# A change to a kernel

A Trainium2 kernel in Tile. Each change is traced through the code before it is run; then its result is given, and at the end why.

## The inputs

From the reference program:

~~~python
kernel_name = 'mk_macaron_d1_jaxref_r8_2745a8'
_drawn_inputs = setup_inputs
def setup_inputs(seed: int=0):
    np.random.seed(seed)
    _w = jnp.asarray
    def _L0_attn_setup():
        import jax, jax.numpy as jnp
        import numpy as np
        import math
        HIDDEN = 256
        NUM_HEADS = 16
        HEAD_SIZE = HIDDEN // NUM_HEADS
        BATCH = 2
        SEQ = 256
        key = jax.random.key(seed)
        k_x, k_wq, k_bq, k_wo, k_bo = jax.random.split(key, 5)
        scale_in = 1.0 / math.sqrt(HIDDEN)
        return {'x': jax.random.normal(k_x, (BATCH, SEQ, HIDDEN), dtype=jnp.float32), 'Wqkv': jax.random.normal(k_wq, (HIDDEN, 3 * HIDDEN), dtype=jnp.float32) * scale_in, 'bqkv': jax.random.normal(k_bq, (3 * HIDDEN,), dtype=jnp.float32) * 0.01, 'Wo': jax.random.normal(k_wo, (HIDDEN, HIDDEN), dtype=jnp.float32) * scale_in, 'bo': jax.random.normal(k_bo, (HIDDEN,), dtype=jnp.float32) * 0.01}
    _L0_attn_in = _L0_attn_setup()
    def _L0_ffn_setup():
        import jax, jax.numpy as jnp
        import numpy as np
        HIDDEN = 256
        N_EXPERTS = 8
        N_SHARED = 2
        TOP_K = 2
        MOE_FF = 176
        SHARED_FF = N_SHARED * MOE_FF
        SCALE = 2.5
        BATCH, SEQ = (2, 128)
        key = jax.random.key(seed)
        ks = jax.random.split(key, 8)
        s = 0.02
        return {'hidden_states': jax.random.normal(ks[0], (BATCH, SEQ, HIDDEN), jnp.float32), 'gate_w': jax.random.normal(ks[1], (N_EXPERTS, HIDDEN), jnp.float32) * s, 'shared_wg': jax.random.normal(ks[2], (SHARED_FF, HIDDEN), jnp.float32) * s, 'shared_wu': jax.random.normal(ks[3], (SHARED_FF, HIDDEN), jnp.float32) * s, 'shared_wd': jax.random.normal(ks[4], (HIDDEN, SHARED_FF), jnp.float32) * s, 'exp_wg': jax.random.normal(ks[5], (N_EXPERTS, MOE_FF, HIDDEN), jnp.float32) * s, 'exp_wu': jax.random.normal(ks[6], (N_EXPERTS, MOE_FF, HIDDEN), jnp.float32) * s, 'exp_wd': jax.random.normal(ks[7], (N_EXPERTS, HIDDEN, MOE_FF), jnp.float32) * s}
    _L0_ffn_in = _L0_ffn_setup()
    _d = {'L0_attn_x': _L0_attn_in['x'], 'L0_attn_Wqkv': _L0_attn_in['Wqkv'], 'L0_attn_bqkv': _L0_attn_in['bqkv'], 'L0_attn_Wo': _L0_attn_in['Wo'], 'L0_attn_bo': _L0_attn_in['bo'], 'L0_ffn_gate_w': _L0_ffn_in['gate_w'], 'L0_ffn_shared_wg': _L0_ffn_in['shared_wg'], 'L0_ffn_shared_wu': _L0_ffn_in['shared_wu'], 'L0_ffn_shared_wd': _L0_ffn_in['shared_wd'], 'L0_ffn_exp_wg': _L0_ffn_in['exp_wg'], 'L0_ffn_exp_wu': _L0_ffn_in['exp_wu'], 'L0_ffn_exp_wd': _L0_ffn_in['exp_wd']}
    _x0 = _d['L0_attn_x']
    _d['L0_attn_x'] = jax.random.normal(jax.random.fold_in(jax.random.key(seed), 1), (4, 512, 256), dtype=_x0.dtype)
    del _x0
    return _d
def setup_inputs(seed=0):
    import zlib
    import numpy as np
    out = dict(_drawn_inputs(seed))
    spreads = {}
    factors = {'L0_attn_bqkv': 4.878,
     'L0_attn_bo': 5.872,
     'L0_ffn_gate_w': 8.569,
     'L0_ffn_shared_wg': 2.893,
     'L0_ffn_shared_wu': 2.862,
     'L0_ffn_shared_wd': 2.857,
     'L0_ffn_exp_wg': 2.721,
     'L0_ffn_exp_wu': 2.692,
     'L0_ffn_exp_wd': 2.679}
    for name, (base, spread) in spreads.items():
        noise = np.random.default_rng([zlib.crc32(name.encode()), seed]).standard_normal(out[name].shape)
        drawn = base * np.exp(spread * noise) if base else spread * noise
        out[name] = jnp.asarray(drawn.astype(out[name].dtype))
    for name, factor in factors.items():
        out[name] = (out[name] * factor).astype(out[name].dtype)
    return out
~~~

## The kernel

This version passes the check below. Parts that the changes do not touch are left out, as marked.

~~~python
from contextlib import ExitStack
import concourse.bass as bass
import concourse.tile as tile
from concourse import mybir
from concourse.masks import make_causal_mask, make_identity, make_lower_triangular
from concourse._compat import with_exitstack
F32 = mybir.dt.float32
I32 = mybir.dt.int32
U32 = mybir.dt.uint32
PE = mybir.EngineType.PE
SP = mybir.EngineType.SP
AF = mybir.ActivationFunctionType
ALU = mybir.AluOpType
AX = mybir.AxisListType
PSUM = bass.MemoryType.PSUM
DRAM = bass.MemoryType.DRAM
P = 128
B = 4
S = 512
D = 256
NT = S // P
KD = D // P
# ... lines 23 to 25 left out
NH = 2
E = 8
FE = 176
FS = 352
NC = 3
G2 = 2 * FE
FH = FE // 2
T = B * S
# ... lines 34 to 40 stand in the diff
DROP = -1e30
BIG = 3e38
def rows_of(c):
    return min(P, FS - c * P)
@with_exitstack
def macaron(ctx: ExitStack, tc: tile.TileContext, x_in, wqkv_in, bqkv_in, wo_in, bo_in, gate_in,
            swg_in, swu_in, swd_in, egu_in, ewd_in, out):
    nc = tc.nc
    const = ctx.enter_context(tc.tile_pool(name="const", bufs=1))
    work = ctx.enter_context(tc.tile_pool(name="work", bufs=2))
    dram = ctx.enter_context(tc.tile_pool(name="dram", bufs=1, space=DRAM))
    ps = ctx.enter_context(tc.tile_pool(name="ps", bufs=2, space=PSUM))
    ctx.enter_context(tc.manual_schedule())
    def pair_of_banks(name):
        return ps.tile([P, 2, S], F32, tag="pair", name=name)
    def bank(name, tag="single"):
        return ps.tile([P, S], F32, tag=tag, name=name)
    def dense(name):
        return bank(name, "dense")
    xs = [const.tile([P, NT, D], F32, name=f"x{b}") for b in range(B)]
    def load_x(b, eng):
        eng.dma_start(out=xs[b], in_=x_in[b].rearrange("(n p) d -> p n d", p=P))
    gw = const.tile([P, KD, E], F32, name="gw")
    wsg = const.tile([P, KD, FS], F32, name="wsg")
    wsu = const.tile([P, KD, FS], F32, name="wsu")
    wsd = const.tile([P, NC, D], F32, name="wsd")
    wgu = const.tile([P, KD, E * G2], F32, name="wgu")
    wd = const.tile([FH, 2, E * D], F32, name="wd")
    wqkv = const.tile([P, KD, 3 * D], F32, name="wqkv")
    wo = const.tile([P, KD, D], F32, name="wo")
    bv = const.tile([P, D], F32, name="bv")
    bo = const.tile([P, D], F32, name="bo")
    bqk = const.tile([P, 2, NH], F32, name="bqk")
# ... lines 74 to 82 left out
    for lo in (0, E * G2 // 2):
        hi = lo + E * G2 // 2
        nc.sync.dma_start(out=wgu[:, :, lo:hi], in_=egu_in[:, lo:hi].rearrange("(k p) f -> p k f", p=P))
# ... lines 86 to 88 left out
    nc.sync.dma_start(out=bv, in_=bqkv_in[2 * D:3 * D].partition_broadcast(P))
    nc.sync.dma_start(out=bo, in_=bo_in.partition_broadcast(P))
    with nc.allow_non_contiguous_dma(reason="512 biases, once"):
        nc.sync.dma_start(out=bqk, in_=bqkv_in[0:2 * D].rearrange("(s h p) -> p s h", s=2, h=NH))
    ident = const.tile([P, P], F32, name="ident")
    make_identity(nc, ident)
    power = const.tile([P, NT], F32, name="power")
    nc.vector.memset(power, -0.5)
    desc = const.tile([P, NT, E], F32, name="desc")
    for e in range(E):
        nc.vector.memset(desc[:, :, e:e + 1], float(E - e))
    triangle = const.tile([P, S], F32, name="triangle")
    nc.gpsimd.memset(triangle, 0.0)
    make_causal_mask(nc, triangle[:, S - P:S], mask_val=DROP)
    later = const.tile([P, P], F32, name="later")
    make_lower_triangular(nc, later, val=1.0, diag=False)
    ones = const.tile([P, P], F32, name="ones")
    nc.gpsimd.memset(ones, 1.0)
    nfloor = const.tile([P, NT], F32, name="nfloor")
    nc.gpsimd.memset(nfloor, -MASKED)
    nc.gpsimd.affine_select(
        out=nfloor, in_=nfloor, compare_op=ALU.not_equal, fill=BIG,
        base=-(S - 1), pattern=[[P, NT]], channel_multiplier=1,
    )
    def numbers(pool, name, pattern, base=0, channel=0):
        t = pool.tile([P] + [n for _, n in pattern], F32, name=name)
        nc.gpsimd.iota(t, pattern=pattern, base=base, channel_multiplier=channel,
                       allow_small_or_imprecise_dtypes=True)
# ... lines 117 to 124 stand in the diff
    nc.gpsimd.iota(blank[:, D:D + 1], pattern=[[0, 1]], base=T, channel_multiplier=1,
                   allow_small_or_imprecise_dtypes=True)
    nc.gpsimd.memset(blank[:, D + 1:D + 2], -1.0)
    ticked = const.tile([1, 1], F32, name="ticked")
# ... lines 129 to 138 stand in the diff
    extra = const.tile([P, 2], F32, name="extra")
    qscale = const.tile([P, 2], F32, name="qscale")
    qbias = const.tile([P, 2, NH], F32, name="qbias")
    kbias = const.tile([P, 2, NH], F32, name="kbias")
    def blanks():
        nc.gpsimd.memset(va, 0.0)
        nc.gpsimd.memset(va[:, :, :, 0:1], 1.0)
        for v in range(2):
            nc.gpsimd.memset(spread[v], 0.0)
    def constants():
        blocks = ident.rearrange("p (r c) -> p r c", c=32)
        for v in range(2):
            nc.vector.tensor_reduce(own[:, v:v + 1], blocks[:, :, 16 * v:16 * v + 16], AX.XY, ALU.add)
            at0 = 16 * (1 - v)
            nc.vector.tensor_reduce(extra[:, v:v + 1], blocks[:, :, at0:at0 + 1], AX.XY, ALU.add)
        nc.vector.tensor_scalar(qscale, extra, -0.25, 0.25, ALU.mult, ALU.add)
        for v in range(2):
            nc.vector.tensor_scalar(qbias[:, v], bqk[:, 0], qscale[:, v:v + 1], None, ALU.mult)
            nc.vector.tensor_scalar(
                kbias[:, v], bqk[:, 1], own[:, v:v + 1], extra[:, v:v + 1], ALU.mult, ALU.add
            )
    stats, roots, shifts, normed = {}, {}, {}, {}
    def measure(b, tiles=range(NT)):
        if tiles[0] == 0:
            stats[b] = work.tile([P, NT, 2], F32, tag="mv", name="mv", bufs=4)
        for t in tiles:
            st = work.tile([P, 6], F32, tag="st", name="st", bufs=4)
            nc.vector.bn_stats(st, xs[b][:, t, :])
            nc.vector.bn_aggr(stats[b][:, t, :], st)
    def root(b):
        rs = work.tile([P, NT], F32, tag="rs", name="rs", bufs=4)
        nc.gpsimd.tensor_scalar(rs, stats[b][:, :, 1], EPS, None, ALU.add)
        nc.gpsimd.tensor_tensor(rs, rs, power, ALU.pow)
        roots[b] = rs
    def offset(b):
        shift = work.tile([P, NT], F32, tag="nmr", name="nmr", bufs=4)
        nc.vector.scalar_tensor_tensor(shift, stats[b][:, :, 0], -1.0, roots[b], ALU.mult, ALU.mult)
        shifts[b] = shift
    def scale(b, tiles=range(NT), pool=None):
        if tiles[0] == 0:
            normed[b] = (pool or work).tile([P, NT, W], F32, tag="xn", name="xn", bufs=4 if pool else 2)
        for t in tiles:
            nc.scalar.activation(
                normed[b][:, t, 0:D], xs[b][:, t, :], AF.Identity,
                bias=shifts[b][:, t:t + 1], scale=roots[b][:, t:t + 1],
            )
    def transposed(src, k, dst):
        pt = dense("pt")
        for t in range(NT):
# ... lines 188 to 195 stand in the diff
        tc.add_to_no_dep_group(group, ins)
        members.append(ins)
    def tick():
        nc.gpsimd.memset(ticked, 0.0)
    def after(ins, others):
        for o in others:
            tc.add_manual_dep(ins, o.name, SYNC, reason="rows written through indices")
    def small(tag, shape=(P, NT, E)):
        return work.tile(list(shape), F32, tag=tag, name=tag)
    def over(v):
        return v.unsqueeze(2).to_broadcast([P, NT, E])
    def logits(b, half):
        if half == 0:
            tops[b] = {"pl": dense("pl")[:, 0:NT * E].rearrange("p (t e) -> p t e", e=E)}
        pl = tops[b]["pl"]
        for t in (2 * half, 2 * half + 1):
            for k in range(KD):
                nc.tensor.matmul(
                    pl[:, t, :], lhsT=rowsT[b][:, k, t * P:(t + 1) * P], rhs=gw[:, k, :],
                    start=(k == 0), stop=(k == KD - 1),
                )
    def sigmoid(b, i):
        r = tops[b]
        if i == 0:
            r["sc"] = small("r_sc")
            nc.vector.tensor_scalar(r["sc"], r["pl"], -80.0, None, ALU.max)
            nc.scalar.activation(r["sc"], r["sc"], AF.Exp, scale=-1.0)
        else:
            nc.vector.tensor_scalar(r["sc"], r["sc"], 1.0, None, ALU.add)
            nc.vector.reciprocal(r["sc"], r["sc"])
    def top(b, n):
        r = tops[b]
        if n == 0:
            r["best"] = small("r_best", (P, 2, NT))
            r["hot"] = small("r_hot", (P, 2, NT, E))
            src = r["sc"]
        else:
            src = small("r_rest")
            nc.vector.scalar_tensor_tensor(src, r["hot"][:, 0], -4.0, r["sc"], ALU.mult, ALU.add)
        m = r["best"][:, n]
        nc.vector.tensor_reduce(m, src, AX.X, ALU.max)
        eq = small("r_eq")
        nc.vector.tensor_tensor(eq, src, over(m), ALU.is_equal)
        nc.vector.tensor_tensor(eq, eq, desc, ALU.mult)
# ... lines 240 to 264 stand in the diff
        nc.tensor.matmul(pp, lhsT=ones, rhs=cum.rearrange("p t e -> p (t e)"), start=False, stop=True)
        row = small("r_row")
        nc.vector.tensor_tensor(row, pp.rearrange("p (t e) -> p t e", e=E), first_row, ALU.add)
        sel = small("r_sel", (P, 2, NT, E))
        nc.vector.tensor_tensor(sel, r["hot"], row.unsqueeze(1).to_broadcast([P, 2, NT, E]), ALU.mult)
        dest = small("r_dest", (P, 2, NT))
# ... lines 271 to 277 stand in the diff
        rec = small("r_rec", (P, NT))
        nc.vector.reciprocal(rec, den)
        g = work.tile([P, 2, NT], F32, tag="gate", name="gate", bufs=B + 1)
# ... lines 281 to 293 stand in the diff
        return nc.values_load(
# ... lines 295 to 354 stand in the diff
                    nc.tensor.transpose(pt[:, i, k], xb[:, i, k * P:(k + 1) * P], ident)
            xT = fp.tile([P, 2, KD, P], F32, tag="xT", name="xT", bufs=2)
# ... lines 357 to 365 stand in the diff
                to[:, 0:n], second[:, 0:n], float(T), xb[:, 0:n, D], ALU.mult, ALU.add
# ... lines 367 to 376 stand in the diff
                        start=(k == 0), stop=(k == KD - 1),
                    )
            a = fp.tile([P, 2, FE], F32, tag="ab", name="ab", bufs=2)
            nc.scalar.activation(a[:, 0:n], gu[:, 0:n, 0:FE], AF.Silu)
            hb = fp.tile([P, 2, FE], F32, tag="hb", name="hb", bufs=2)
# ... lines 382 to 388 stand in the diff
                    nc.tensor.transpose(pt[:, i, c], hb[:, i, c * FH:(c + 1) * FH], ident)
            hT = fp.tile([FH, 2, 2, P], F32, tag="hT", name="hT", bufs=2)
# ... lines 391 to 400 stand in the diff
                        start=(c == 0), stop=(c == 1),
                    )
            y = fp.tile([P, 2, D], F32, tag="yb", name="yb", bufs=3)
# ... lines 404 to 415 stand in the diff
            if s + AHEAD < N:
                load(s + AHEAD)
# ... lines 418 to 451 stand in the diff
            in_=xs[b][:, 2 * q:2 * q + 2],
        )
    hs, halves, pending, waiting = {}, {}, [], []
    UNITS = NC + 2
    def shared(b, i, silu):
        xnT = rowsT[b]
        if i < NC:
            c, m = i, rows_of(i)
            gs = pair_of_banks("gs")
            for n, w in ((0, wsg), (1, wsu)):
                for k in range(KD):
                    nc.tensor.matmul(
                        gs[:m, n], lhsT=w[:, k, c * P:c * P + m], rhs=xnT[:, k, :],
                        start=(k == 0), stop=(k == KD - 1),
                    )
            def gated():
                h = hs[b, c] = work.tile([P, S], F32, tag="h", name="h", bufs=NC + 1)
# ... lines 469 to 471 left out
                else:
                    nc.scalar.activation(h[:m], gs[:m, 0], AF.Tanh, scale=0.5)
                    nc.vector.scalar_tensor_tensor(h[:m], h[:m], 1.0, gs[:m, 0], ALU.add, ALU.mult)
                nc.vector.tensor_tensor(h[:m], h[:m], gs[:m, 1], ALU.mult)
            return gated
        q = i - NC
        po = dense("po").rearrange("p (i d) -> p i d", d=D)
        for i in range(2):
            t = 2 * q + i
            for c in range(NC):
                m = rows_of(c)
                nc.tensor.matmul(
                    po[:, i, :], lhsT=hs[b, c][:m, t * P:(t + 1) * P], rhs=wsd[:m, c, :],
                    start=(c == 0), stop=(c == NC - 1),
                )
        def added():
            xv = xs[b][:, 2 * q:2 * q + 2, :]
            nc.vector.scalar_tensor_tensor(xv, po, halves[b], xv, ALU.mult, ALU.add)
        return added
    def flush():
        while pending:
            pending.pop(0)()
    def fill(silu=True, lag=1):
        flush()
        pending.append(shared(*waiting.pop(0), silu))
        if not lag:
            flush()
    def wait_with(b):
        waiting.extend((b, i) for i in range(UNITS))
    LEAD = 10
    PER = 2 * NT
    TILES = [0, 3, 2, 1]
    def attention(ap, beside):
        xnTs, qs, ks, mxs, oTs, prs, os = {}, {}, {}, {}, {}, {}, {}
        wes, sums, ats, aTs, avs = {}, {}, {}, {}, {}
        def turn_in(b, k):
            if k == 0:
                xnTs[b] = work.tile([P, KD, S], F32, tag="xnT", name="xnT")
            transposed(normed[b], k, xnTs[b])
        def project(b, half, s):
            xnT = xnTs[b]
            pq = dense("pq")
            for k in range(KD):
                c0 = s * D + half * P
                nc.tensor.matmul(
                    pq, lhsT=wqkv[:, k, c0:c0 + P], rhs=xnT[:, k, :], start=(k == 0), stop=(k == KD - 1)
                )
            name = ("qT", "kT")[s]
            to = ap.tile([P, 2, S], F32, tag=name, name=name, bufs=3)
            for v in range(2):
                if s == 0:
                    nc.vector.tensor_scalar(
                        to[:, v], pq, qscale[:, v:v + 1], qbias[:, v, half:half + 1], ALU.mult, ALU.add
                    )
                else:
                    nc.scalar.activation(
                        to[:, v], pq, AF.Identity, bias=kbias[:, v, half:half + 1], scale=own[:, v:v + 1]
                    )
            (qs, ks)[s][b, half] = to
        def values(b, i):
            xnT = xnTs[b]
# ... lines 533 to 554 left out
        def rows(r):
            return slice(32 * r, 32 * r + 32)
        def max_pair(w, pair):
            b, g, t = w // 16, w // 4 % 4, TILES[w % 4]
            half, v, n = g // 2, g % 2, (t + 1) * P
# ... lines 560 to 587 left out
        def exp_pair(w, pair):
            b, g, c = w // 16, w // 4 % 4, w % 4
            half, v, n = g // 2, g % 2, S - c * P
# ... lines 591 to 605 left out
        def weigh(j, part):
            b, g = j // 4, j % 4
            if part == 0:
                avs[j] = dense("av")
            av = avs[j]
            for c in (2 * part, 2 * part + 1):
                pr = prs.pop(4 * j + c)
                for r in range(4):
                    nc.tensor.matmul(
                        av[rows(r), c * P:S], lhsT=va[:, c, 4 * g + r, :], rhs=pr[:, r],
                        start=(c == 0), stop=(c == NT - 1),
                    )
            if part == 1:
                if g == 0:
                    oTs[b] = ap.tile([P, NG, S], F32, tag="oT", name="oT")
                nc.scalar.copy(oTs[b][:, g, :], av)
# ... lines 622 to 640 left out
                ats[b] = ap.tile([P, NT, D], F32, tag="at", name="at")
# ... lines 642 to 652 left out
        def turn(b, k):
            if k == 0:
                aTs[b] = work.tile([P, KD, S], F32, tag="fT", name="aT")
            transposed(ats[b], k, aTs[b])
        def output(b, i):
            aT = aTs[b]
            py = dense("py").rearrange("p (j d) -> p j d", d=D)
# ... lines 660 to 666 left out
            xv = xs[b][:, 2 * i:2 * i + 2]
            nc.vector.tensor_tensor(xv, xv, py, ALU.add)
        def at_round(s, f, *args):
            beside.setdefault(s, []).append((f, args))
        NW = 16 * B
        for b in range(B):
            r0 = 4 * PER * b
            last = b == B - 1
            if b > 0:
                for s, f, *args in (
# ... lines 677 to 679 left out
                ):
                    at_round(r0 + s, f, b, *args)
            for s, f, *args in (
                (7, behind), (9, bias, 0), (11, bias, 1), (22, masked_weight),
                (24, masked, 0), (26, masked, 1), (28, masked, 2), (30, masked, 3),
            ):
                at_round(r0 + s, f, b, *args)
            if not last:
                for s, f, *args in (
                    (36, normalize, 0), (37, normalize, 1), (38, normalize, 2), (39, normalize, 3),
                    (41, turn, 0), (42, turn, 1), (44, output, 0), (45, output, 1),
                ):
                    at_round(r0 + s, f, b, *args)
        for j in range(4 * B):
            at_round(PER * j + PER - 1 - LEAD, spread_out, j)
            at_round(PER * j - 2, shift, j)
            if j < 4 * B - 1:
                at_round(PER * j + 8, weigh, j, 0)
                at_round(PER * j + 10, weigh, j, 1)
        def run(first, end):
            for s in range(first, end):
# ... lines 701 to 705 left out
                for f, args in beside.get(s, []):
                    f(*args)
        fetch(0, 0)
        fill()
        for t in (0, 1):
            merge(0, 0, t)
            measure(0, (t,))
        for i in range(NT, 2 * NT):
            weighted(0, 0, i)
            joined(0, 0, i)
        fill()
        measure(0, (2, 3))
        root(0)
        fill()
        offset(0)
        scale(0)
        for k in range(KD):
            turn_in(0, k)
        project(0, 0, 0)
        project(0, 0, 1)
        at_round(-9, fill)
        at_round(-7, flush)
        at_round(-7, project, 0, 1, 0)
        at_round(-5, project, 0, 1, 1)
        at_round(-3, values, 0, 0)
        at_round(-1, values, 0, 1)
# ... lines 732 to 753 stand in the diff
        fill()
# ... lines 755 to 763 stand in the diff
        transposed(normed[b], k, rowsT[b])
    def start(fp):
        def turned(b):
            for k in range(KD):
                turn_out(b, k, None if b == B - 1 else fp)
        def scored(b):
            for half in range(2):
                logits(b, half)
        def choose(b):
# ... lines 773 to 785 stand in the diff
        def units(n):
            for _ in range(n):
                fill()
        for b in range(B):
            wait_with(b)
        measure(0)
        root(0)
        measure(1, (0, 1))
        offset(0)
        scale(0, pool=fp)
        measure(1, (2, 3))
        root(1)
        blanks()
        turned(0)
        offset(1)
        scale(1, pool=fp)
# ... lines 802 to 807 stand in the diff
        units(1)
        offset(2)
        scale(2, pool=fp)
# ... lines 811 to 818 stand in the diff
        offset(3)
        scale(3, pool=fp)
        units(1)
        scatter(1)
        scored(2)
        sigmoid(2, 0)
        units(1)
        choose(2)
        units(1)
        turned(3)
        scatter(2)
        scored(3)
        sigmoid(3, 0)
        units(1)
        choose(3)
        units(1)
# ... lines 835 to 846 stand in the diff
    def fetch_kept(b):
# ... lines 848 to 854 stand in the diff
    for b in range(1, B):
        r0 = 8 * NT * b
        at_round(r0 - 41, fetch, 0, b)
        for i in range(2 * NT):
            at_round(r0 - 36 + i, weighted, 0, b, i)
            at_round(r0 - 35 + i, joined, 0, b, i)
        for t in range(NT):
            at_round(r0 - 28 + t, measure, b, (t,))
        at_round(r0 - 24, root, b)
        at_round(r0 - 22, offset, b)
        for i in range(2):
            at_round(r0 - 20 + i, scale, b, (2 * i, 2 * i + 1))
    for b in range(B - 1):
        r0 = 8 * NT * b
        for t in range(NT):
            at_round(r0 + 46 + t, measure, b, (t,))
        at_round(r0 + 50, root, b)
        at_round(r0 + 52, offset, b)
        for i in range(2):
            at_round(r0 + 53 + i, scale, b, (2 * i, 2 * i + 1))
            at_round(r0 + 55 + i, turn_out, b, i)
            at_round(r0 + 59 + i, logits, b, i)
        at_round(r0 + 61, sigmoid, b, 0)
        at_round(r0 + 62, sigmoid, b, 1)
# ... lines 879 to 890 stand in the diff
    at_round(89, keep, 1)
    at_round(104, fetch_kept, 1)
    at_round(117, wait_with, 1)
    for s in (118, 121, 124, 127):
        at_round(s, fill, False)
    at_round(127, wait_with, 2)
    at_round(127, wait_with, 3)
    with tc.tile_pool(name="attention", bufs=1) as ap:
# ... lines 899 to 939 stand in the diff
    from concourse.bass_utils import run_bass_kernel_spmd
    a = {k.split("_", 1)[1]: np.asarray(v) for k, v in inputs.items()}
    heads = np.arange(D).reshape(NH, 4, 2, HD).transpose(0, 2, 1, 3).reshape(D)
    cols = np.concatenate([np.arange(2 * D), 2 * D + heads])
    given = {
        "x": a["attn_x"],
        "wqkv": a["attn_Wqkv"][:, cols],
# ... lines 947 to 949 left out
        "gate": a["ffn_gate_w"].T,
        "swg": a["ffn_shared_wg"].T,
        "swu": a["ffn_shared_wu"].T,
        "swd": a["ffn_shared_wd"].T,
        "egu": np.concatenate([a["ffn_exp_wg"], a["ffn_exp_wu"]], axis=1).reshape(E * G2, D).T,
        "ewd": a["ffn_exp_wd"].transpose(2, 0, 1).reshape(FE, E * D),
    }
    nc = bacc.Bacc("TRN2", target_bir_lowering=False, num_devices=1)
    arrays, args = {}, []
    for name, v in given.items():
        v = np.ascontiguousarray(v)
        arrays[f"in_{name}"] = v
        args.append(nc.dram_tensor(f"in_{name}", v.shape, mybir.dt.from_np(v.dtype), kind="ExternalInput").ap())
    args.append(nc.dram_tensor("out", (B, S, D), F32, kind="ExternalOutput").ap())
    with tile.TileContext(nc) as tc:
        macaron(tc, *args)
    r = run_bass_kernel_spmd(nc, [arrays], core_ids=[0])
    return r.results[0]["out"]
~~~

## The check

Each version is built for the chip and then run in the instruction-level simulator with its race detector on. The run must end, and the outputs must be finite and agree with the reference within bounds. A version can fail by a data race, a semaphore race, a deadlock, NaN or inf, wrong values, a read of memory that it has not written, or a refusal by the build. The simulator fills memory that was never written with NaN and refuses most reads of bytes that still belong to an earlier tile. Tile gives a tile its slot at its first write; tiles of one tag take their slots in the order in which the code first writes them, while other ready work may be reordered; a deadlock over slots is found when the kernel is built.

## Change 1, to the kernel above

~~~diff
--- before.py
+++ after.py
@@ -34,7 +34,10 @@
 W = D + 16
 ROWS = T + P
 PADROW = E * ROWS
-NB = T * 2 // P + E - 1
+GROUPS = [range(B), range(B - 1), range(B - 1, B)]
+FIRST, MOST, LAST = range(3)
+NBS = [len(bs) * S * 2 // P + E - 1 for bs in GROUPS]
+NB = max(NBS)
 EPS = 1e-5
 SCALE = 2.5
 MASKED = -10000.0
@@ -117,8 +120,8 @@
         return t
     token = numbers(const, "token", [[P, B * NT]], channel=1)
     first_row = numbers(const, "first_row", [[0, NT], [ROWS, E]])
-    filled = numbers(const, "filled", [[0, E], [P, T // P]])
-    block = numbers(const, "block", [[1, NB], [0, E]])
+    filled = numbers(const, "filled", [[P, T // P]])
+    block = numbers(const, "block", [[1, NB]])
     block_row = numbers(const, "block_row", [[P, NB]])
     blank = const.tile([P, W], F32, name="blank")
     nc.gpsimd.memset(blank, 0.0)
@@ -129,10 +132,9 @@
     warm = const.tile([P, 1], F32, name="warm")
     nc.scalar.activation(warm, ones[:, 0:1], AF.Exp)
     dispatched, returned = {}, {}
-    for layer in (0, 2):
-        dispatched[layer] = dram.tile([PADROW + P, W], F32, name=f"dispatched{layer}")
-        returned[layer] = dram.tile([2 * T, D], F32, name=f"returned{layer}")
-        nc.sync.dma_start(out=dispatched[layer][PADROW:PADROW + P, :], in_=blank)
+    for g in range(len(GROUPS)):
+        dispatched[g] = dram.tile([PADROW + P, W], F32, name=f"dispatched{g}")
+        returned[g] = dram.tile([2 * T, D], F32, name=f"returned{g}")
     va = const.tile([P, NT, H, 32], F32, name="va")
     spread = [const.tile([P, NT, 4, 32], F32, name=f"spread{v}") for v in range(2)]
     own = const.tile([P, 2], F32, name="own")
@@ -188,8 +190,8 @@
             nc.tensor.transpose(pt[:, t * P:(t + 1) * P], src[:, t, k * P:(k + 1) * P], ident)
         nc.scalar.copy(dst[:, k, :], pt)
     rowsT, counts, gates, tops = {}, {}, {}, {}
-    moves = {0: [], 2: []}
-    backs = {0: [], 2: []}
+    moves = [[] for _ in GROUPS]
+    backs = [[] for _ in GROUPS]
     SYNC = mybir.DependencyInfo(mybir.DependencyClass.Sync, mybir.DependencyReason.DATA)
     def apart(group, members, ins):
         tc.declare_no_dep(ins, group=group, reason="distinct rows")
@@ -240,25 +242,27 @@
         km = r[n] = small(f"r_km{n}", (P, NT))
         nc.vector.tensor_reduce(km, eq, AX.X, ALU.max)
         nc.vector.tensor_tensor(r["hot"][:, n], eq, over(km), ALU.is_equal)
-    def count(layer, b):
+    def count(group, b):
         r = tops[b]
         r["both"] = small("r_both")
         nc.vector.tensor_tensor(r["both"], r["hot"][:, 0], r["hot"][:, 1], ALU.add)
-        if b == 0:
-            counts[layer] = const.tile([P, B * NT + 1, E], F32, name=f"counts{layer}")
-            nc.vector.memset(counts[layer][:, 0], 0.0)
-        cum = counts[layer]
+        bs = GROUPS[group]
+        if b == bs[0]:
+            counts[group] = const.tile([P, len(bs) * NT + 1, E], F32, name=f"counts{group}")
+            nc.vector.memset(counts[group][:, 0], 0.0)
+        cum = counts[group]
         for t in range(NT):
-            n = b * NT + t
+            n = (b - bs[0]) * NT + t
             nc.vector.tensor_tensor(cum[:, n + 1], cum[:, n], r["both"][:, t], ALU.add)
     def label(b):
         xn = normed[b]
         nc.gpsimd.memset(xn[:, :, D + 2:W], 0.0)
         nc.gpsimd.tensor_copy(xn[:, :, D], token[:, NT * b:NT * (b + 1)])
         nc.gpsimd.tensor_copy(xn[:, :, D + 1], tops[b][0])
-    def rank(layer, b):
+    def rank(group, b):
         r = tops[b]
-        cum = counts[layer][:, b * NT:(b + 1) * NT]
+        n = (b - GROUPS[group][0]) * NT
+        cum = counts[group][:, n:n + NT]
         pp = dense("pp")[:, 0:NT * E]
         both = r["both"]
         nc.tensor.matmul(pp, lhsT=later, rhs=both.rearrange("p t e -> p (t e)"), start=True, stop=False)
@@ -271,7 +275,7 @@
         nc.vector.tensor_reduce(dest, sel, AX.X, ALU.add)
         at = r["at"] = work.tile([P, 2, NT], U32, tag="r_at", name="r_at")
         nc.vector.tensor_copy(at, dest)
-    def gate(layer, b):
+    def gate(group, b):
         best = tops[b]["best"]
         den = small("r_den", (P, NT))
         nc.vector.scalar_tensor_tensor(den, best[:, 0], 1e-20, best[:, 1], ALU.add, ALU.add)
@@ -281,13 +285,13 @@
         nc.vector.scalar_tensor_tensor(
             g, best, 0.5 * SCALE, rec.unsqueeze(1).to_broadcast([P, 2, NT]), ALU.mult, ALU.mult
         )
-        gates[layer, b] = g
-    def send(layer, b, i):
+        gates[group, b] = g
+    def send(group, b, i):
         t, n = i // 2, i % 2
         at = tops[b]["at"]
         tick()
-        apart(f"moved{layer}", moves[layer], nc.gpsimd.indirect_dma_start(
-            out=dispatched[layer][:], out_offset=bass.IndirectOffsetOnAxis(ap=at[:, n, t:t + 1], axis=0),
+        apart(f"moved{group}", moves[group], nc.gpsimd.indirect_dma_start(
+            out=dispatched[group][:], out_offset=bass.IndirectOffsetOnAxis(ap=at[:, n, t:t + 1], axis=0),
             in_=normed[b][:, t, :], in_offset=None,
         ).ins)
     def value(ap, engine, top):
@@ -295,60 +299,72 @@
             ap, engines=[engine], min_val=0, max_val=top,
             skip_runtime_bounds_check_because="the table is made from counts that add up to the tokens",
         )
-    def plan(fp, layer):
-        def small(name, shape, dt=F32):
-            return fp.tile(list(shape), dt, tag=name, name=name)
+    tables = {}
+    def plan(group, pool=None):
+        nb, tiles = NBS[group], len(GROUPS[group]) * NT
+        spare, used = None if pool else work.tile([P, S], F32, tag="h", name="spare", bufs=NC + 1), [0]
+        def small(name, shape, dt=F32, keep=False):
+            if pool or keep:
+                return (pool or work).tile(list(shape), dt, tag=f"p_{name}{group}", name=f"p_{name}", bufs=1)
+            n = shape[1] * (shape[2] if len(shape) > 2 else 1)
+            lo, used[0] = used[0], used[0] + n
+            t = spare[:, lo:lo + n]
+            return t.rearrange("p (a b) -> p a b", b=shape[2]) if len(shape) > 2 else t
         total = dense("total")[:, 0:E]
-        nc.tensor.matmul(total, lhsT=ones, rhs=counts[layer][:, B * NT], start=True, stop=True)
-        pads = small("p_pads", (P, E), I32)
+        nc.tensor.matmul(total, lhsT=ones, rhs=counts[group][:, tiles], start=True, stop=True)
+        apart(f"moved{group}", moves[group], nc.sync.dma_start(
+            out=dispatched[group][PADROW:PADROW + P, :], in_=blank
+        ).ins)
+        pads = small("pads", (P, E), I32, True)
         nc.vector.tensor_tensor(pads, total, first_row[:, 0], ALU.add)
         for e in range(E):
             r = value(pads[0:1, e:e + 1], SP, PADROW - P)
-            apart(f"moved{layer}", moves[layer], nc.sync.dma_start(
-                out=dispatched[layer][bass.ds(r, P), :], in_=blank
+            apart(f"moved{group}", moves[group], nc.sync.dma_start(
+                out=dispatched[group][bass.ds(r, P), :], in_=blank
             ).ins)
-        more = small("p_more", (P, E, T // P))
+        more = small("more", (P, E, tiles))
         nc.vector.tensor_tensor(
-            more, total.unsqueeze(2).to_broadcast([P, E, T // P]), filled, ALU.is_gt
+            more, total.unsqueeze(2).to_broadcast([P, E, tiles]),
+            filled[:, 0:tiles].unsqueeze(1).to_broadcast([P, E, tiles]), ALU.is_gt,
         )
-        need = small("p_need", (P, E))
+        need = small("need", (P, E))
         nc.vector.tensor_reduce(need, more, AX.X, ALU.add)
-        end = small("p_end", (P, E))
+        end = small("end", (P, E))
         nc.vector.tensor_tensor_scan(end, ones[:, 0:E], need, 0.0, ALU.mult, ALU.add)
-        ends = end.unsqueeze(1).to_broadcast([P, NB, E])
-        past = small("p_past", (P, NB, E))
-        nc.vector.tensor_tensor(past, block, ends, ALU.is_ge)
-        ex = small("p_ex", (P, NB))
+        ends = end.unsqueeze(1).to_broadcast([P, nb, E])
+        past = small("past", (P, nb, E))
+        nc.vector.tensor_tensor(past, block[:, 0:nb].unsqueeze(2).to_broadcast([P, nb, E]), ends, ALU.is_ge)
+        ex = small("ex", (P, nb))
         nc.vector.tensor_reduce(ex, past, AX.X, ALU.add)
         nc.vector.tensor_tensor(past, past, ends, ALU.mult)
-        st = small("p_st", (P, NB))
+        st = small("st", (P, nb))
         nc.vector.tensor_reduce(st, past, AX.X, ALU.max)
-        row = small("p_row", (P, NB))
-        nc.vector.scalar_tensor_tensor(row, st, -float(P), block_row, ALU.mult, ALU.add)
+        row = small("row", (P, nb))
+        nc.vector.scalar_tensor_tensor(row, st, -float(P), block_row[:, 0:nb], ALU.mult, ALU.add)
         nc.vector.scalar_tensor_tensor(row, ex, float(ROWS), row, ALU.mult, ALU.add)
-        rows_i = small("p_rows", (P, NB), I32)
+        rows_i = small("rows", (P, nb), I32, True)
         nc.vector.tensor_scalar(rows_i, row, float(PADROW), None, ALU.min)
-        gu_i = small("p_gu", (P, NB), I32)
+        gu_i = small("gu", (P, nb), I32, True)
         nc.vector.tensor_scalar(gu_i, ex, E - 1.0, float(G2), ALU.min, ALU.mult)
-        d_i = small("p_d", (P, NB), I32)
+        d_i = small("d", (P, nb), I32, True)
         nc.vector.tensor_scalar(d_i, ex, E - 1.0, float(D), ALU.min, ALU.mult)
-        number = small("p_number", (P, NB))
+        number = small("number", (P, nb), keep=True)
         nc.vector.tensor_scalar(number, ex, -1.0, float(E), ALU.mult, ALU.add)
-        return rows_i, gu_i, d_i, number
-    NPAIRS = (NB + 1) // 2
-    def experts(fp, layer, table, filled_steps):
-        rows_i, gu_i, d_i, number = table
-        pairs = [list(range(j, min(j + 2, NB))) for j in range(0, NB, 2)]
+        tables[group] = rows_i, gu_i, d_i, number
+    def experts(fp, groups, beside):
+        pairs = [(g, list(range(j, min(j + 2, NBS[g])))) for g in groups for j in range(0, NBS[g], 2)]
         xbs, ids, xTs, hbs, hTs = {}, {}, {}, {}, {}
         def load(p):
+            g, js = pairs[p]
             xb = fp.tile([P, 2, W], F32, tag="xb", name="xb", bufs=5)
-            for i, j in enumerate(pairs[p]):
-                r = value(rows_i[0:1, j:j + 1], SP, PADROW)
-                ins = nc.sync.dma_start(out=xb[:, i], in_=dispatched[layer][bass.ds(r, P), :]).ins
-                after(ins, moves[layer])
+            for i, j in enumerate(js):
+                r = value(tables[g][0][0:1, j:j + 1], SP, PADROW)
+                ins = nc.sync.dma_start(out=xb[:, i], in_=dispatched[g][bass.ds(r, P), :]).ins
+                after(ins, moves[g])
             xbs[p] = xb
         def turn_rows(p):
-            xb, n = xbs.pop(p), len(pairs[p])
+            g, js = pairs[p]
+            xb, n, j = xbs.pop(p), len(js), js[0]
             pt = bank("xt").rearrange("p (i k q) -> p i k q", i=2, k=KD)
             for i in range(n):
                 for k in range(KD):
@@ -357,9 +373,8 @@
             nc.scalar.copy(xT[:, 0:n], pt[:, 0:n])
             xTs[p] = xT
             second = fp.tile([P, 2], F32, tag="second", name="second", bufs=3)
-            j = pairs[p][0]
             nc.vector.tensor_tensor(
-                second[:, 0:n], xb[:, 0:n, D + 1], number[:, j:j + n], ALU.not_equal
+                second[:, 0:n], xb[:, 0:n, D + 1], tables[g][3][:, j:j + n], ALU.not_equal
             )
             to = fp.tile([P, 2], U32, tag="to", name="to", bufs=6)
             nc.vector.scalar_tensor_tensor(
@@ -367,10 +382,11 @@
             )
             ids[p] = to
         def gate_up(p):
-            xT, n = xTs.pop(p), len(pairs[p])
+            g, js = pairs[p]
+            xT, n = xTs.pop(p), len(js)
             gu = pair_of_banks("gu")
-            for i, j in enumerate(pairs[p]):
-                o = value(gu_i[0:1, j:j + 1], PE, (E - 1) * G2)
+            for i, j in enumerate(js):
+                o = value(tables[g][1][0:1, j:j + 1], PE, (E - 1) * G2)
                 for k in range(KD):
                     nc.tensor.matmul(
                         gu[:, i, 0:G2], lhsT=xT[:, i, k], rhs=wgu[:, k, bass.ds(o, G2)],
@@ -382,7 +398,7 @@
             nc.vector.tensor_tensor(hb[:, 0:n], a[:, 0:n], gu[:, 0:n, FE:G2], ALU.mult)
             hbs[p] = hb
         def turn_hidden(p):
-            hb, n = hbs.pop(p), len(pairs[p])
+            hb, n = hbs.pop(p), len(pairs[p][1])
             pt = dense("ht")[0:FH].rearrange("p (i c q) -> p i c q", i=2, c=2)
             for i in range(n):
                 for c in range(2):
@@ -391,10 +407,11 @@
             nc.vector.tensor_copy(hT[:, 0:n], pt[:, 0:n])
             hTs[p] = hT
         def down(p):
-            hT, n, to = hTs.pop(p), len(pairs[p]), ids.pop(p)
+            g, js = pairs[p]
+            hT, n, to = hTs.pop(p), len(js), ids.pop(p)
             py = bank("yb").rearrange("p (i d) -> p i d", d=D)
-            for i, j in enumerate(pairs[p]):
-                o = value(d_i[0:1, j:j + 1], PE, (E - 1) * D)
+            for i, j in enumerate(js):
+                o = value(tables[g][2][0:1, j:j + 1], PE, (E - 1) * D)
                 for c in range(2):
                     nc.tensor.matmul(
                         py[:, i], lhsT=hT[:, i, c], rhs=wd[:, c, bass.ds(o, D)],
@@ -404,12 +421,12 @@
             nc.scalar.copy(y[:, 0:n], py[:, 0:n])
             for i in range(n):
                 tick()
-                apart(f"back{layer}", backs[layer], nc.gpsimd.indirect_dma_start(
-                    out=returned[layer][:], out_offset=bass.IndirectOffsetOnAxis(ap=to[:, i:i + 1], axis=0),
+                apart(f"back{g}", backs[g], nc.gpsimd.indirect_dma_start(
+                    out=returned[g][:], out_offset=bass.IndirectOffsetOnAxis(ap=to[:, i:i + 1], axis=0),
                     in_=y[:, i], in_offset=None, bounds_check=2 * T - 1, oob_is_err=False,
                 ).ins)
         AHEAD = 3
-        N = NPAIRS
+        N = len(pairs)
         for p in range(AHEAD):
             load(p)
         for s in range(N + 3):
@@ -418,34 +435,34 @@
             for f, p in ((turn_rows, s), (gate_up, s - 1), (turn_hidden, s - 2), (down, s - 3)):
                 if 0 <= p < N:
                     f(p)
-            if s in filled_steps:
-                fill()
+            for f, *args in beside.get(s, ()):
+                f(*args)
     fetched = {}
-    def fetch(layer, b, pool=None):
-        ys = fetched[layer, b] = (pool or work).tile(
+    def fetch(group, b, pool=None, both=False):
+        ys = fetched[group, b] = (pool or work).tile(
             [P, 2, NT, D], F32, tag="ys", name="ys", bufs=B if pool else 1
         )
         for q in range(NT // 2):
             for n in range(2):
                 lo = n * T + b * S + 2 * q * P
-                ins = (nc.scalar if pool and n else nc.sync).dma_start(
+                ins = (nc.scalar if both and n else nc.sync).dma_start(
                     out=ys[:, n, 2 * q:2 * q + 2],
-                    in_=returned[layer][lo:lo + 2 * P, :].rearrange("(t p) d -> p t d", p=P),
+                    in_=returned[group][lo:lo + 2 * P, :].rearrange("(t p) d -> p t d", p=P),
                 ).ins
-                after(ins, backs[layer])
-    def merge(layer, b, t):
+                after(ins, backs[group])
+    def merge(group, b, t):
         for n in range(2):
             nc.vector.scalar_tensor_tensor(
-                xs[b][:, t], fetched[layer, b][:, n, t], gates[layer, b][:, n, t:t + 1], xs[b][:, t],
+                xs[b][:, t], fetched[group, b][:, n, t], gates[group, b][:, n, t:t + 1], xs[b][:, t],
                 ALU.mult, ALU.add,
             )
-    def weighted(layer, b, i):
+    def weighted(group, b, i):
         t, n = i // 2, i % 2
-        y = fetched[layer, b][:, n, t]
-        nc.scalar.mul(y, y, gates[layer, b][:, n, t:t + 1])
-    def joined(layer, b, i):
+        y = fetched[group, b][:, n, t]
+        nc.scalar.mul(y, y, gates[group, b][:, n, t:t + 1])
+    def joined(group, b, i):
         t, n = i // 2, i % 2
-        nc.gpsimd.tensor_tensor(xs[b][:, t], xs[b][:, t], fetched[layer, b][:, n, t], ALU.add)
+        nc.gpsimd.tensor_tensor(xs[b][:, t], xs[b][:, t], fetched[group, b][:, n, t], ALU.add)
     def store(b, q):
         nc.sync.dma_start(
             out=out[b, 2 * q * P:(2 * q + 2) * P, :].rearrange("(n p) d -> p n d", p=P),
@@ -732,22 +749,24 @@
         run(-LEAD, 2 * NW)
         b, j = B - 1, 4 * B - 1
         top(b - 1, 1)
-        count(2, b - 1)
+        count(MOST, b - 1)
         label(b - 1)
         weigh(j, 0)
+        weigh(j, 1)
         fill()
-        weigh(j, 1)
+        rank(MOST, b - 1)
+        for i in range(2 * NT):
+            send(MOST, b - 1, i)
+        gate(MOST, b - 1)
+        fill()
         normalize(b, 0)
         normalize(b, 1)
-        rank(2, b - 1)
-        for i in range(2 * NT):
-            send(2, b - 1, i)
-        gate(2, b - 1)
-        fill()
         normalize(b, 2)
         normalize(b, 3)
+        fill()
         for k in range(KD):
             turn(b, k)
+        plan(MOST)
         fill()
         output(b, 0)
         measure(b, (0, 1))
@@ -755,9 +774,6 @@
         output(b, 1)
         measure(b, (2, 3))
         root(b)
-        fill()
-        offset(b)
-        scale(b)
     def turn_out(b, k, pool=None, tag="fT"):
         if k == 0:
             rowsT[b] = (pool or work).tile([P, KD, S], F32, tag=tag, name="fT", bufs=B - 1 if pool else 2)
@@ -773,13 +789,13 @@
             sigmoid(b, 1)
             for n in range(2):
                 top(b, n)
-            count(0, b)
+            count(FIRST, b)
             label(b)
         def scatter(b):
-            rank(0, b)
+            rank(FIRST, b)
             for i in range(2 * NT):
-                send(0, b, i)
-            gate(0, b)
+                send(FIRST, b, i)
+            gate(FIRST, b)
         def wide(n):
             for _ in range(n):
                 fill(True)
@@ -802,6 +818,8 @@
         scored(0)
         measure(2)
         root(2)
+        measure(3)
+        root(3)
         sigmoid(0, 0)
         turned(1)
         choose(0)
@@ -811,8 +829,6 @@
         scored(1)
         scatter(0)
         sigmoid(1, 0)
-        measure(3)
-        root(3)
         units(1)
         choose(1)
         turned(2)
@@ -835,12 +851,11 @@
         scatter(3)
         units(1)
         flush()
-        table = plan(fp, 0)
+        plan(FIRST, fp)
         units(2)
         constants()
         units(3)
         flush()
-        return table
     kept = dram.tile([P, KD, S], F32, name="kept")
     def keep(b):
         nc.sync.dma_start(out=kept, in_=rowsT[b])
@@ -848,7 +863,9 @@
         rowsT[b] = work.tile([P, KD, S], F32, tag="xnT", name="kT")
         nc.sync.dma_start(out=rowsT[b], in_=kept)
     with tc.tile_pool(name="experts0", bufs=1) as fp:
-        experts(fp, 0, start(fp), (NPAIRS, NPAIRS + 1, NPAIRS + 2))
+        start(fp)
+        n = (NBS[FIRST] + 1) // 2
+        experts(fp, [FIRST], {s: [(fill,)] for s in (n, n + 1, n + 2)})
     beside = {}
     def at_round(s, f, *args):
         beside.setdefault(s, []).append((f, args))
@@ -879,12 +896,12 @@
         at_round(r0 + 63, top, b, 0)
         if b < B - 2:
             at_round(r0 + 64, top, b, 1)
-            at_round(r0 + 65, count, 2, b)
+            at_round(r0 + 65, count, MOST, b)
             at_round(r0 + 65, label, b)
-            at_round(r0 + 67, rank, 2, b)
+            at_round(r0 + 67, rank, MOST, b)
             for i in range(2 * NT):
-                at_round(r0 + 68 + i, send, 2, b, i)
-            at_round(r0 + 77, gate, 2, b)
+                at_round(r0 + 68 + i, send, MOST, b, i)
+            at_round(r0 + 77, gate, MOST, b)
     at_round(59, wait_with, 0)
     for s in (63, 67, 71, 75, 79):
         at_round(s, fill, False, 0)
@@ -899,41 +916,45 @@
         attention(ap, beside)
     with tc.tile_pool(name="experts2", bufs=1) as fp:
         b = B - 1
-        fill()
+        steps = {}
+        def at_step(s, f, *args):
+            steps.setdefault(s, []).append((f, *args))
+        at_step(0, offset, b)
+        at_step(0, scale, b)
+        at_step(1, fill)
         for k in range(KD):
-            turn_out(b, k, tag="xnT")
+            at_step(2, turn_out, b, k, None, "xnT")
         for half in range(2):
-            logits(b, half)
-        sigmoid(b, 0)
-        fill()
-        sigmoid(b, 1)
+            at_step(3, logits, b, half)
+        at_step(4, sigmoid, b, 0)
+        at_step(5, sigmoid, b, 1)
         for n in range(2):
-            top(b, n)
-        count(2, b)
-        label(b)
-        fill()
-        rank(2, b)
+            at_step(5 + n, top, b, n)
+        at_step(6, count, LAST, b)
+        at_step(6, label, b)
+        at_step(7, rank, LAST, b)
         for i in range(2 * NT):
-            send(2, b, i)
-        gate(2, b)
-        fill()
-        flush()
-        table = plan(fp, 2)
-        fill()
-        experts(fp, 2, table, (0,))
-        flush()
-        for b in range(B):
-            fetch(2, b, fp)
-        for b in range(B):
-            for q in range(NT // 2):
-                merge(2, b, 2 * q)
-                if q == 0:
-                    merge(2, b, 1)
-                else:
-                    for i in (2 * NT - 2, 2 * NT - 1):
-                        weighted(2, b, i)
-                        joined(2, b, i)
-                store(b, q)
+            at_step(8 + i // 2, send, LAST, b, i)
+        at_step(8, gate, LAST, b)
+        at_step(9, plan, LAST, fp)
+        for s in (10, 11, 12, 13, 14):
+            at_step(s, fill)
+        at_step(15, flush)
+        n = (NBS[MOST] + 1) // 2 + 2
+        for c in range(B - 1):
+            at_step(n + c, fetch, MOST, c, fp)
+            for t in range(NT):
+                at_step(n + 2 + 2 * c + t // 2, merge, MOST, c, t)
+                if t % 2:
+                    at_step(n + 2 + 2 * c + t // 2, store, c, t // 2)
+        experts(fp, [MOST, LAST], steps)
+        fetch(LAST, b, fp, True)
+        for q in range(NT // 2):
+            merge(LAST, b, 2 * q)
+            for i in (4 * q + 2, 4 * q + 3):
+                weighted(LAST, b, i)
+                joined(LAST, b, i)
+            store(b, q)
 def kernel(**inputs):
     import numpy as np
     import concourse.bacc as bacc
~~~

### Trace

**Step 1. Hunks in order.**
- Constants: `NB` becomes `GROUPS`, `NBS` and their maximum.
- `filled` and `block` shrink and are broadcast when read.
- `dispatched`, `returned`, `moves` and `backs` exist three times. The PADROW blank write moves into `plan`.
- `count`, `rank`, `gate` and `send` take a group, with indices relative to its first batch.
- `plan` uses a pool, or kept `work` tiles plus a `spare` of tag "h".
- `experts` runs pairs of several groups and calls `beside` entries after each step.
- `fetch` gains `both`; `merge`, `weighted` and `joined` take a group.
- The attention tail is reordered, with `plan(MOST)` inside it. `offset` and `scale` of batch 3 leave it.
- `start`: `measure(3)` and `root(3)` move earlier.
- The last block: batch 3's routing runs at steps 0 to 9 of the experts, six fills and a flush at 1 and 10 to 15, fetches and merges from step 18.

**Step 2. Sizes.** `NBS` is 32+7=39, 24+7=31, 8+7=15. `counts` tiles have 17, 13 and 5 rows of E. Batch 3 in LAST uses n = 0 to 3, and the total is read at `counts[group][:, tiles]` with tiles = 4, the row just written. `filled[:, 0:tiles]` is in bounds of 16, and `block[:, 0:nb]` of 39. The broadcast reads are zero-step DVE inputs of SBUF. The sizes hold.

**Step 3. Rows of `dispatched`.** Does the moved blank overlap the pad writes, with which it now shares a no-dependency group? The largest pad start is (E-1)*ROWS + T = PADROW - P, so that write ends at PADROW, where the blank begins. The loads call `after(ins, moves[g])`, and the blank is in that list before any load of the group. `load(16)`, the first LAST pair, is at s = 13, while `plan(LAST)` runs at step 9. These rows are ordered.

**Step 4. `spare`.** The columns in `plan(MOST)`: 96 + 8 + 8 + 248 + 31 + 31 + 31 = 453 of 512. The pieces are disjoint, and each is written before it is read. Tag "h" has four slots. By the fill count of step 5, h(2,0) is the only live `h` at that moment, so `spare` may take the slot of h(1,0), whose last reader, unit (1,4), was issued three fills before. The slot becomes free again when `plan` ends, before h(3,0). No cycle there.

**Step 5. Which shared unit does each fill issue?** After round 59 there are five fills of batch 0, then four at 118 to 127: (1,0) to (1,3). The tail has five: (1,4), (2,0), (2,1), (2,2), (2,3), the fifth being the unchanged `fill()` after `measure(b, (0, 1))`. The six in the expert steps are (2,4) at step 1, then (3,0) to (3,4) at 10 to 14. That adds to 20, and (3,0) comes after `rowsT[3]` is made at step 2. The count closes.

**Step 6. How long does (2,4) hold PSUM?** It has i = 4, so q = 1 and `po = dense("po")`. Its reader is `added`, put into `pending` and called only by `flush`. Step 1's `fill` flushes before it appends. The next flush is inside step 10's `fill`. So this `po` holds one slot of tag "dense" from step 1 to step 10. Pool `ps` has `bufs=2`, and pair, single and dense already take 4 + 2 + 2 banks, all eight that the Trainium skill's PSUM page gives. One dense slot is left for steps 2 to 9.

**Step 7. Walk that slot.**
- Step 2: `turn_hidden(0)` writes `ht` and copies it out by `nc.vector.tensor_copy(hT...)`. Then two `turn_out` calls each write a `pt`, read at once by `nc.scalar.copy`. One at a time, fine.
- Step 3: `turn_hidden(1)` likewise. Then `logits` for both halves writes `pl = dense("pl")`. Its only reader is `sigmoid(b, 0)`, at `at_step(4, ...)`. At the end of step 3, `po` and `pl` hold both slots.
- Step 4: the pair stages come before `beside`: `turn_rows(4)`, `gate_up(3)`, `turn_hidden(2)`, `down(1)`, and only then `sigmoid(b, 0)`. `turn_hidden(2)` first writes a third `dense` tile.

**Step 8. Can that third tile get a slot?** It needs `pl` or `po` released. `pl` is released by `nc.vector.tensor_scalar(r["sc"], r["pl"], -80.0, ...)`, which the code puts behind `nc.vector.tensor_copy(hT[:, 0:n], pt[:, 0:n])` on VectorE. That copy waits for the transposes, the transposes wait for the slot, and the slot waits for the instruction behind the copy. `po` is no way out, as its reader is six steps later on the same engine. With VectorE in code order this is a closed cycle. The Trainium skill says the VectorE queue is strict FIFO, so the chip would not pull the sigmoid forward either.

**Step 9. Could the scheduler lift the sigmoid over the copy?** Its data are ready: `pl` is complete, and tag r_sc has two slots. Free reordering would resolve the cycle. But the kernel enters `tc.manual_schedule()`, which points to the code's order being kept. What that call permits is not in the printed lines. The printed rest of the kernel stays within two live dense tiles at such places: the fills beside attention in rounds 63 to 79 use `lag` 0, and in the old last block `logits` was followed by `sigmoid(b, 0)` with no dense tile between them, although a `po` was pending. The interleaving with `turn_hidden` is what is new.

**Step 10. The other dense uses.** Step 7 `rank` has `pp` beside `po`, and `pp` is read in the same call. Step 9 `plan` has `total` beside `po`, read by `pads` and `more` at once. In the tail, moving `weigh(j, 1)` before the fill leaves (1,3)'s `po` and `av` live, which is two, and `av` is copied out in that call. Only step 4 needs three.

**Step 11. Late fetches.** n = 16 + 2 = 18. `down(15)`, the last of MOST, runs at s = 18 before `beside`, so `backs[MOST]` is complete when `fetch(MOST, 0, fp)` reads it. The merges end at step 25 of 0 to 26. The four `ys` tiles fit `bufs=B`. After the loop `backs[LAST]` is complete too. `fetch` and the merges name the right group.

**Step 12. Forecast.** Indices, row ranges and DMA order hold. The fault met first is the third dense tile at expert step 4, with `po` of (2,4) unread until step 10 and `pl` unread until after `turn_hidden(2)`. Under code order this is a slot deadlock that the build would find. The doubt is whether ready work may pass under the manual schedule. The forecast is a deadlock.

Verdict before the run: it deadlocks (chance of passing: 27 in 100).

### Result

The version deadlocked.

~~~text
DeadlockException: Deadlock detected!
Tile xb_5903 (needed by I-5907, InstDMACopy from kernel.py::362) is waiting for a slot of tag 'xb' (without tag= or offset=, a tile's tag is its name) of pool 'experts2' (bufs=5); all of that tag's slots are held by xb_5553, xb_5608, xb_5680, xb_5746, xb_5820.
Tile ht_5715 (needed by I-5716, InstMatmult from kernel.py::405) is waiting for a slot of tag 'dense' of pool 'ps' (bufs=2); all of that tag's slots are held by pl_5671, po_5546.
If the tiles on a line above must be live at the same time, raise bufs= for their tag or give some of them another tag.
  line 985, in kernel: with tile.TileContext(nc) as tc:
~~~

## Trying a fix

Steps 7 and 8 found this fault: the message's second line has `ht_5715` as the third dense tile, held off by `po_5546` and `pl_5671`. The `xb_5903` line follows from that stall. Code order must read `pl` before the next `turn_hidden`; moving its reader suffices.

~~~diff
--- before.py
+++ after.py
@@ -927,5 +927,5 @@
         for half in range(2):
             at_step(3, logits, b, half)
-        at_step(4, sigmoid, b, 0)
+        at_step(3, sigmoid, b, 0)
         at_step(5, sigmoid, b, 1)
         for n in range(2):
~~~

`sigmoid(b, 0)` now follows both `logits` calls in step 3, so `pl` frees its slot before `turn_hidden(2)`. The pending `po` still occupies the other slot until step 10, but `ht`, `pp` and `total` each have their reader issued before the next dense tile. No tile is added. A later slot wait or a race hidden by this deadlock remains possible, though the printed counts show none. Chance of passing: 82 in 100.

The patched version passed the check.

The run confirms that reading `pl` in step 3 lets the build and simulation finish; the patched version was not run on a chip. The patch cures the fault: the third live tile is gone. It gives up no fill or overlap of the change, only the later place of the sigmoid. "Code order must read `pl` before the next `turn_hidden`" is too strong: flushing `po` before step 3 would also leave a slot.

## Why change 1 failed

A tile's slot comes back only after its last reader, so where no other slot of the tag can come free, that reader may not stand, on its engine, behind an instruction that waits for the slot, itself or through others. Here the `hT` copy waits for it through the transposes. The rule comes from the message's slot limit together with code order. Before the change, a `po` was also pending across `logits`, but no `turn_hidden` stood between `logits` and `sigmoid(b, 0)`.

On a chip. The build stops while the instructions are being ordered, so no program exists and nothing reaches a chip.

The trace in hindsight. The forecast was right. Steps 6 to 8 decided it, and the fill count of step 5 recounts correctly (5 + 4 + 5 + 6 = 20).

Step 1 is false in "batch 3's routing runs at steps 0 to 9": `at_step(8 + i // 2, send, LAST, b, i)` puts the last sends at step 11. Step 3's order survives, since `load(16)` is issued at s = 13.

Step 9 left open what `tc.manual_schedule()` permits; the failing run settles that the ready sigmoid did not pass the blocked copy here. The trace did not foresee the xb wait. The patched version keeps the `po` of (2,4) unread until step 10, so its pass bears out step 10: only step 4 needed three dense tiles.

To carry over. When work that leaves a tile unread until later code is interleaved with a pipeline using the same tag, count the live tiles of that tag at each step. Where a step needs more than `bufs`, check whether every instruction that could free a slot stands, on its engine, behind one that waits for the slot, directly or through other instructions.
